# Causal score maxima rebuilt on 64-query quarters: new score units, mask, maxima layout and shift-row transfers

A Trainium2 kernel in raw Bass, reviewed for correctness before it was run.

## The reference

~~~python
import numpy as np
import jax
import jax.numpy as jnp
def _softmax(x, axis=-1):
    return jax.nn.softmax(x, axis=axis)
def _gelu(x):
    return jax.nn.gelu(x, approximate=True)
def _silu(x):
    return jax.nn.silu(x)
def _sigmoid(x):
    return jax.nn.sigmoid(x)
def _layernorm(x, axis=-1, eps=1e-05):
    m = jnp.mean(x, axis=axis, keepdims=True)
    v = jnp.var(x, axis=axis, keepdims=True)
    return (x - m) / jnp.sqrt(v + eps)
def _scatter_add(tgt, idx, src, axis=0):
    return tgt.at[idx].add(src)
def _segment_sum(src, seg, n):
    return jax.ops.segment_sum(src, seg, n)
kernel_name = 'mk_sandwich_d1_jaxref_r8_51b853'
def setup_inputs(seed: int=0):
    np.random.seed(seed)
    _w = jnp.asarray
    def _L0_attn_setup():
        import jax, jax.numpy as jnp
        import numpy as np
        import math
        D_MODEL = 128
        NUM_HEADS = 16
        D_HEAD = D_MODEL // NUM_HEADS
        BATCH = 4
        SEQ = 256
        def _trunc_normal(key, shape, sd):
            return sd * jax.random.truncated_normal(key, -3.0, 3.0, shape, dtype=jnp.float32)
        key = jax.random.key(seed)
        kx, kq, kk, kv, ko = jax.random.split(key, 5)
        sd = (2.0 / (NUM_HEADS * D_HEAD + D_MODEL)) ** 0.5
        x = jax.random.normal(kx, (BATCH, SEQ, D_MODEL), dtype=jnp.float32)
        WQ = _trunc_normal(kq, (NUM_HEADS, D_HEAD, D_MODEL), sd)
        WK = _trunc_normal(kk, (NUM_HEADS, D_HEAD, D_MODEL), sd)
        WV = _trunc_normal(kv, (NUM_HEADS, D_HEAD, D_MODEL), sd)
        WO = _trunc_normal(ko, (NUM_HEADS, D_MODEL, D_HEAD), sd)
        return {'x': x, 'WQ': WQ, 'WK': WK, 'WV': WV, 'WO': WO}
    _L0_attn_in = _L0_attn_setup()
    def _L0_ffn_setup():
        import jax, jax.numpy as jnp
        import numpy as np
        E, D, F = (8, 128, 512)
        B, S = (4, 256)
        def _layernorm(x, g, b, eps=1e-05):
            mu = jnp.mean(x, axis=-1, keepdims=True)
            var = jnp.var(x, axis=-1, keepdims=True)
            return (x - mu) * jax.lax.rsqrt(var + eps) * g + b
        key = jax.random.key(seed)
        ks = jax.random.split(key, 5)
        return {'input_features': jax.random.normal(ks[0], (B, S, D), jnp.float32), 'centroids': jax.random.normal(ks[1], (E, D), jnp.float32) * 0.1, 'ln_g': jnp.ones((E, D), jnp.float32), 'ln_b': jnp.zeros((E, D), jnp.float32), 'w1': jax.random.normal(ks[2], (E, F, D), jnp.float32) * (1.0 / np.sqrt(D).astype(np.float32)), 'b1': jnp.zeros((E, F), jnp.float32), 'w2': jax.random.normal(ks[3], (E, D, F), jnp.float32) * (1.0 / np.sqrt(F).astype(np.float32)), 'b2': jnp.zeros((E, D), jnp.float32)}
    _L0_ffn_in = _L0_ffn_setup()
    _d = {'L0_attn_x': _L0_attn_in['x'], 'L0_attn_WQ': _L0_attn_in['WQ'], 'L0_attn_WK': _L0_attn_in['WK'], 'L0_attn_WV': _L0_attn_in['WV'], 'L0_attn_WO': _L0_attn_in['WO'], 'L0_ffn_centroids': _L0_ffn_in['centroids'], 'L0_ffn_ln_g': _L0_ffn_in['ln_g'], 'L0_ffn_ln_b': _L0_ffn_in['ln_b'], 'L0_ffn_w1': _L0_ffn_in['w1'], 'L0_ffn_b1': _L0_ffn_in['b1'], 'L0_ffn_w2': _L0_ffn_in['w2'], 'L0_ffn_b2': _L0_ffn_in['b2']}
    _x0 = _d['L0_attn_x']
    _d['L0_attn_x'] = jax.random.normal(jax.random.fold_in(jax.random.key(seed), 1), (16, 256, 128), dtype=_x0.dtype)
    del _x0
    return _d
def reference(L0_attn_x, L0_attn_WQ, L0_attn_WK, L0_attn_WV, L0_attn_WO, L0_ffn_centroids, L0_ffn_ln_g, L0_ffn_ln_b, L0_ffn_w1, L0_ffn_b1, L0_ffn_w2, L0_ffn_b2):
    def _L0_attn_ref(x, WQ, WK, WV, WO):
        import jax, jax.numpy as jnp
        import numpy as np
        import math
        D_MODEL = 128
        NUM_HEADS = 16
        D_HEAD = D_MODEL // NUM_HEADS
        BATCH = 4
        SEQ = 256
        def _trunc_normal(key, shape, sd):
            return sd * jax.random.truncated_normal(key, -3.0, 3.0, shape, dtype=jnp.float32)
        Q = jnp.einsum('bsd,hkd->bhsk', x, WQ)
        K = jnp.einsum('bsd,hkd->bhsk', x, WK)
        V = jnp.einsum('bsd,hkd->bhsk', x, WV)
        d_k = Q.shape[-1]
        scores = jnp.einsum('bhqd,bhkd->bhqk', Q, K) / math.sqrt(d_k)
        seq_len = x.shape[-2]
        causal = jnp.tril(jnp.ones((seq_len, seq_len), dtype=bool))
        scores = jnp.where(causal, scores, -jnp.inf)
        probs = jax.nn.softmax(scores, axis=-1)
        attn = jnp.einsum('bhqk,bhkv->bhqv', probs, V)
        return jnp.einsum('bhsv,hdv->bsd', attn, WO)
    def _L0_ffn_ref(input_features, centroids, ln_g, ln_b, w1, b1, w2, b2):
        import jax, jax.numpy as jnp
        import numpy as np
        E, D, F = (8, 128, 512)
        B, S = (4, 256)
        def _layernorm(x, g, b, eps=1e-05):
            mu = jnp.mean(x, axis=-1, keepdims=True)
            var = jnp.var(x, axis=-1, keepdims=True)
            return (x - mu) * jax.lax.rsqrt(var + eps) * g + b
        Bf, Sf, Df = input_features.shape
        x = input_features.reshape(-1, Df)
        aff = x @ centroids.T
        assign = jnp.argmax(aff, axis=1)
        order = jnp.argsort(assign)
        xs = x[order]
        es = assign[order]
        alpha = jax.nn.sigmoid(jnp.take_along_axis(aff[order], es[:, None], axis=1))
        nE = centroids.shape[0]
        y = jnp.zeros_like(xs)
        for e in range(nE):
            h = _layernorm(xs, ln_g[e], ln_b[e])
            h = jax.nn.relu(h @ w1[e].T + b1[e])
            ye = xs + h @ w2[e].T + b2[e]
            y = y + jnp.where((es == e)[:, None], ye, 0.0)
        out_sorted = alpha * y + (1.0 - alpha) * xs
        inv = jnp.argsort(order)
        return out_sorted[inv].reshape(Bf, Sf, Df)
    x = L0_attn_x
    x = x + _layernorm(_L0_attn_ref(_layernorm(x, axis=-1), L0_attn_WQ, L0_attn_WK, L0_attn_WV, L0_attn_WO), axis=-1)
    x = x + _layernorm(_L0_ffn_ref(_layernorm(x, axis=-1), L0_ffn_centroids, L0_ffn_ln_g, L0_ffn_ln_b, L0_ffn_w1, L0_ffn_b1, L0_ffn_w2, L0_ffn_b2), axis=-1)
    return x
_drawn_inputs = setup_inputs
def setup_inputs(seed=0):
    import zlib
    import numpy as np
    out = dict(_drawn_inputs(seed))
    spreads = {'L0_ffn_ln_g': (1.0, 0.2),
     'L0_ffn_ln_b': (0.0, 0.368),
     'L0_ffn_b1': (0.0, 0.375),
     'L0_ffn_b2': (0.0, 0.271)}
    factors = {}
    for name, (base, spread) in spreads.items():
        noise = np.random.default_rng([zlib.crc32(name.encode()), seed]).standard_normal(out[name].shape)
        drawn = base * np.exp(spread * noise) if base else spread * noise
        out[name] = jnp.asarray(drawn.astype(out[name].dtype))
    for name, factor in factors.items():
        out[name] = (out[name] * factor).astype(out[name].dtype)
    return out
~~~

## The kernel before

This version passed the check below.

Parts that the change does not touch are left out, as marked.

~~~python
from contextlib import ExitStack
import numpy as np
import concourse.bass as bass
from concourse import mybir
ALU = mybir.AluOpType
ACT = mybir.ActivationFunctionType
AX_X = mybir.AxisListType.X
F32 = mybir.dt.float32
BF16 = mybir.dt.bfloat16
I32 = mybir.dt.int32
U32 = mybir.dt.uint32
P = 128
EPS = 1e-5
NEG = -1e30
class Nth:
    def __init__(self, k):
        self.k = k
    def plus(self, n):
        return Nth(self.k + n)
    def times(self, a, b=0):
        return a * self.k + b
    def turns(self, ring, a, b=0):
# ... lines 23 to 30 left out
def sandwich_kernel(nc, x, attn_w, w1x, w2t, b2, cent_t, out):
    B, SEQ, D = x.shape
    NH = 16
    DH = D // NH
    E = w1x.shape[0]
    F = w2t.shape[1] // E
    NT = B * SEQ // P
    FC = F // P
    FX = F + 2 + FC
    assert w1x.shape[2] == FX
    NG = NH // 4
    SCALE = float(DH) ** -0.5
    ST = NT + E - 1
    TOK, GATE, EPSV, BIAS, RSTD, GAIN = range(D, D + 6)
    ROW = D + 6
    CAP = (NT + 1) * P
    BASE = P * P
    assert (E - 1) * (NT + 1) + NT - P <= 2 * P
    assert D == P and SEQ == 2 * P and B % 2 == 0
    RING = 3
    UB, XR, OR, WR, ZR = 3, 14, 4, 4, 4
    LEAD = 4
    NPAIR = 6
    SHIFT = P - 2
    xs_dram = nc.dram_tensor("xs_rows", (E * CAP + P, ROW), F32, kind="Internal").ap()
    qk_dram = nc.dram_tensor("qk_parts", (RING, 2, 3, DH, NH, SEQ), BF16, kind="Internal").ap()
    with ExitStack() as ctx:
        def sb(name, shape, dt=F32):
            return ctx.enter_context(nc.sbuf_tensor(name, shape, dt))
        def ps(name, shape, dt=F32):
            return ctx.enter_context(nc.psum_tensor(name, shape, dt))
        def sem(name):
            return ctx.enter_context(nc.semaphore(name))
        wat = sb("wat", [P, 4, D])
        w1s = sb("w1s", [P, WR, FX])
        w2_tab = sb("w2_tab", [P, E * FC * D])
        b2_tab = sb("b2_tab", [P, E * D])
        cent = sb("cent", [P, E])
        ident = sb("ident", [P, P])
        identb = sb("identb", [P, P], BF16)
        causal = sb("causal", [P, 4, P], BF16)
        before = sb("before", [P, P])
        beforeb = sb("beforeb", [P, P], BF16)
        ones = sb("ones", [P, P])
        onesb = sb("onesb", [P, P], BF16)
        mhalf = sb("mhalf", [P, NT])
        x_all = sb("x_all", [P, NT, D])
        pay = sb("pay", [P, RING, 2, ROW])
        fill = sb("fill", [P, ROW])
        fill_at = sb("fill_at", [P, 1], I32)
        mvx = sb("mvx", [P, NT, 2])
        vex = sb("vex", [P, NT])
        rsx = sb("rsx", [P, NT])
        nbx = sb("nbx", [P, NT])
        stx = sb("stx", [P, NT, 6])
        xn = sb("xn", [P, RING, 2, D])
        xnT = sb("xnT", [P, RING, SEQ])
        qkp = sb("qkp", [P, RING, 6, SEQ], BF16)
        res1 = sb("res1", [P, 2, SEQ])
        aug = sb("aug", [P, 2 * RING * NH * SEQ], BF16)
        augv = aug[:, :].rearrange("p (s r h t) -> p s r h t", s=2, r=RING, h=NH)
        qaug, kaug = augv[:, 0], augv[:, 1]
        nmf = sb("nmf", [P, RING, NH, 2])
        nmp = sb("nmp", [P, RING, 2, 2, 16], BF16)
        nmT = sb("nmT", [32, RING, 2, P], BF16)
        vaug = sb("vaug", [P, RING, 2, NH, 32])
        p0 = sb("p0", [P, 2, 4, SEQ])
        p1 = sb("p1", [P, 2, 4, P])
        oT = sb("oT", [P, 2, SEQ])
        rden = sb("rden", [P, 2 * NH])
        on = sb("on", [P, 2, NH, DH])
        onT = sb("onT", [P, SEQ])
        yb = sb("yb", [P, RING, 2, D])
        st_ln = sb("st_ln", [P, 2, 2, 6])
        mv_y = sb("mv_y", [P, 2, 2])
# ... lines 106 to 142 left out
        def carve(table, *shapes):
# ... lines 144 to 146 left out
            for shape in shapes:
# ... lines 148 to 153 left out
                views.append(view)
                at += n
            return views
        (xs,) = carve(x_all, (XR, ROW))
        nh, nT, hs, zb, zf, zn, zo = carve(vaug, (2, D), (2, P), (2, FC, P), (2, D), (ZR, D), (2, D), (OR, D))
        stz = sb("stz", [P, 2, 6])
        mvz = sb("mvz", [P, ZR, 2])
        vez = sb("vez", [P, ZR])
        rsz = sb("rsz", [P, ZR])
        nbz = sb("nbz", [P, ZR])
        S = ps("S", [P, 2, 512])
        ST0 = ps("ST0", [P, 4, SEQ])
        ST1 = ps("ST1", [P, 4, P])
        O = ps("O", [P, 2, SEQ])
        MA = ps("MA", [P, 512])
        MB = ps("MB", [P, 512])
        names = ("w_attn w_cent w_ffn x_in x_next x_rest qzero kone ids_r consts pmem vmem vones "
                 "st_x agg_x ve_x rs_x nb_x xn_r xnT_r xnT_d qk_r hi_d r1_d mid_d parts_d "
                 "v_r v_d s_r red nm_hi nm_d shT_r sh_d st0_r st1_r exp0 exp1 sel0 sel1 pv o_ev "
                 "otr_r rden_d on_d onT_r onT_d y_r y_d "
                 "ln_st ln_ag ln_ve ln_rs x2_d fT_r wo_st wo_ag wo_d cm_r cm_d am_d fT_d ar_r ar_d id_in "
                 "ln_sh chosen ex_d al_p al_d run_d pw_d pf_d pos_d total_r tl ends_d rt pads "
                 "nh_d xsT_r nT_d h_r ha_d hd_d z_r zb_d zf_d st_z agg_z ve_z rs_z nb_z zn_d zo_d").split()
        s = {n: sem(n) for n in names}
        qk_w = [sem(f"qk_w{p}") for p in range(RING)]
        aug_in = [sem(f"aug_in{p}") for p in range(RING)]
        sh_in = [sem(f"sh_in{h}") for h in (0, 1)]
        FIRST_SCAT = (UB + 1 - 2) % RING
        scat = [sem(f"scat{p}") for p in range(RING)]
        w1_in = [sem(f"w1_in{p}") for p in range(WR)]
        xs_in = [sem(f"xs_in{p}") for p in range(XR)]
        out_s = [sem(f"out_s{p}") for p in range(OR)]
        STATS = [(0, 2), (2, 2 * RING), (2 * RING, 4 * RING), (4 * RING, NT // 2 + 2 * RING), (NT // 2 + 2 * RING, NT)]
        block = ctx.enter_context(nc.Block())
        LAST = B - 1
        def part(p, c):
            return qkp[:, p, c:6 - c:5 - 2 * c, :]
        def vgroups(p):
            return vaug[:, p].rearrange("p t (a o j) n -> p (t a) o j n", o=2, j=4)
        NA = FC // 2
        def hidden(p, c):
            if c < NA:
                return S[:, p, c * P:(c + 1) * P]
            return ST0[:, 2 * p:2 * p + 2].rearrange("p a n -> p (a n)")[:, (c - NA) * P:(c - NA + 1) * P]
        def iterations(eng, step):
            for i in range(B + 4):
                step(Nth(i))
        def tiles(eng, step):
            for k in range(-3, ST + 5):
                step(Nth(k))
        def tile(t, stage):
            n = t.plus(stage)
            return n if 0 <= n.k < ST else None
        def column(t, n):
            return w1s[:, t.slot(WR), F + n:F + n + 1]
        def expert(eng, t):
            return eng.value_load(t.pick(eidx)[0:1], min_val=0, max_val=E - 1)
        def at(i, stage):
            b = i.plus(stage)
            return b if 0 <= b.k <= LAST else None
        def pad(eng, experts):
            for e in experts:
                end = eng.value_load(ends[0:1, e:e + 1], min_val=e * CAP, max_val=(e + 1) * CAP - P)
                eng.dma_start(xs_dram[bass.ds(end, P), :], fill[:, :]).then_inc(s["pads"], 16)
        @block.sync
        def _(sp):
# ... lines 220 to 224 left out
            def parts_out(b):
                p = b.slot(RING)
                sp.wait_ge(s["parts_d"], b.times(1, 1))
                if b.follows(RING):
                    sp.wait_ge(aug_in[p], b.turns(RING, 96))
                sp.dma_start(qk_dram[p].rearrange("s c d h t -> (d h) (s c) t"), qkp[:, p]).then_inc(qk_w[p], 16)
            def parts_in(b):
# ... lines 232 to 236 left out
                for n in (3, 2, 1):
                    rows = n * DH
                    sp.dma_start(qaug[row:row + rows, p], qk_dram[p, 0, 0:n].rearrange("c d h t -> (c d) h t"))\
                        .then_inc(aug_in[p], 16)
                    sp.dma_start(kaug[row:row + rows, p], qk_dram[p, 1, 3 - n:3].rearrange("c d h t -> (c d) h t"))\
                        .then_inc(aug_in[p], 16)
                    row += rows
            def shift(b, half):
                p = b.slot(RING)
                sp.wait_ge(s["sh_d"], b.times(2, half + 1))
                if b.follows(RING):
                    sp.wait_ge(s["st1_r"], b.times(NG, -NG * (RING - 1)))
                sp.dma_start(qaug[SHIFT:P, p, 8 * half:8 * half + 8].rearrange("c h (q t) -> c (h q) t", t=P),
                             nmT[:, p, half]).then_inc(sh_in[half], 16)
            parts_out(Nth(0))
            sp.wait_ge(s["qzero"], 1)
            sp.wait_ge(s["kone"], 1)
            parts_in(Nth(0))
            parts_out(Nth(1))
            sp.wait_ge(s["qzero"], 3)
            sp.wait_ge(s["kone"], 3)
            parts_in(Nth(1))
            shift(Nth(0), 0)
            def step(i):
                if b := at(i, 0):
                    shift(b, 1)
                if b := at(i, 2):
                    parts_out(b)
                if b := at(i, 2):
                    parts_in(b)
                if b := at(i, 1):
                    shift(b, 0)
                if i.k <= UB or B + 1 - E + UB < i.k <= B:
# ... lines 270 to 312 left out
        def _(pool):
            g = nc.gpsimd
            two_ones = float(np.array([0x3F803F80], np.uint32).view(np.float32)[0])
            g.memset(ident[:, :], 0.0).then_inc(s["pmem"], 1)
            g.memset(mhalf[:, :], -0.5).then_inc(s["consts"], 1)
            pool.wait_ge(s["pmem"], 1)
            g.affine_select(out=ident[:, :], in_=ident[:, :], compare_op=ALU.not_equal, fill=1.0, base=0,
                            pattern=[[-1, P]], channel_multiplier=1).then_inc(s["consts"], 1)
            def power_x(n):
                lo, hi = STATS[n]
                pool.wait_ge(s["ve_x"], n + 1)
                g.tensor_tensor(rsx[:, lo:hi], vex[:, lo:hi], mhalf[:, lo:hi], op=ALU.pow).then_inc(s["rs_x"], 1)
            pool.wait_ge(s["consts"], 2)
            power_x(0)
            power_x(1)
            g.memset(kaug[:, 0].bitcast(F32), two_ones).then_inc(s["kone"], 1)
            def low(b):
                p = b.slot(RING)
                pool.wait_ge(s["mid_d"], b.times(1, 1))
                if b.follows(RING):
                    pool.wait_ge(qk_w[p], b.turns(RING, 16))
                g.tensor_tensor(part(p, 2), res1[:, :, :], part(p, 1), op=ALU.subtract).then_inc(s["parts_d"], 1)
            def select(i, gr):
                v = p0[:, gr % 2, :, 0:P]
                pool.wait_ge(s["exp0"], i.times(NG, gr + 1))
                g.affine_select(out=v, in_=v, compare_op=ALU.is_ge, fill=0.0, base=0,
                                pattern=[[0, 4], [1, P]], channel_multiplier=-1).then_inc(s["sel0"], 1)
                pool.wait_ge(s["exp1"], i.times(NG, gr + 1))
                v = p1[:, gr % 2]
                g.affine_select(out=v, in_=v, compare_op=ALU.is_ge, fill=0.0, base=0,
                                pattern=[[0, 4], [1, P]], channel_multiplier=-1).then_inc(s["sel1"], 1)
            def power(b, n):
                pool.wait_ge(s["ln_ve"], b.times(2, n + 1))
                if n == 0:
                    ins = g.tensor_tensor(rs_y[:, :], ve_y[:, :], mhalf[:, 0:2], op=ALU.pow)
                else:
                    ins = g.tensor_tensor(pay[:, b.slot(RING), :, RSTD:RSTD + 2], ve_x2[:, :, :],
                                          mhalf[:, 0:4].rearrange("p (t n) -> p t n", n=2), op=ALU.pow)
                ins.then_inc(s["ln_rs"], 1)
            def number(b):
                pool.wait_ge(s["x2_d"], b.times(1, 1))
                g.tensor_copy(pay[:, b.slot(RING), :, TOK].bitcast(I32), b.pick(tokid, 2, 2)).then_inc(s["id_in"], 1)
            def scatter(b, t):
                p = b.slot(RING)
                if t == 0:
                    pool.wait_ge(s["ln_sh"], b.times(1, 1))
                    pool.wait_ge(s["id_in"], b.times(1, 1))
                    pool.wait_ge(s["al_d"], b.times(1, 1))
                    pool.wait_ge(s["pos_d"], b.times(1, 1))
                g.indirect_dma_start(out=xs_dram, out_offset=bass.IndirectOffsetOnAxis(ap=pos[:, p, t:t + 1].bitcast(U32), axis=0),
                                     in_=pay[:, p, t, :], in_offset=None).then_inc(scat[p], 16)
            low(Nth(0))
            g.memset(causal[:, :, :], 0.0).then_inc(s["pmem"], 1)
            g.memset(before[:, :], 1.0).then_inc(s["pmem"], 1)
            g.memset(ones[:, :], 1.0).then_inc(s["consts"], 1)
            g.tensor_copy(identb[:, :], ident[:, :]).then_inc(s["consts"], 1)
            pool.wait_ge(s["pmem"], 3)
            g.affine_select(out=causal[:, :, :], in_=causal[:, :, :], compare_op=ALU.is_ge, fill=NEG, base=0,
                            pattern=[[0, 4], [-1, P]], channel_multiplier=1).then_inc(s["consts"], 1)
            g.affine_select(out=before[:, :], in_=before[:, :], compare_op=ALU.is_gt, fill=0.0, base=0,
                            pattern=[[1, P]], channel_multiplier=-1).then_inc(s["consts"], 1)
            g.memset(kaug[:, 1].bitcast(F32), two_ones).then_inc(s["kone"], 1)
            g.memset(kaug[:, 2].bitcast(F32), two_ones).then_inc(s["kone"], 1)
            low(Nth(1))
            power_x(2)
            g.iota(tokid[:, :], [[P, NT]], base=0, channel_multiplier=1).then_inc(s["ids_r"], 1)
            g.memset(fill[:, :], 0.0).then_inc(s["ids_r"], 1)
            g.iota(fill_at[:, :], [[0, 1]], base=E * CAP, channel_multiplier=1).then_inc(s["ids_r"], 1)
            for table, by, base in ((down, -1, E), (steps, P, 0), (slots, 1, 0), (starts, CAP, -BASE), (run0, CAP // P, -P)):
                g.iota(table[:, :], [[by, table.shape[-1]]], base=base, channel_multiplier=0,
                       allow_small_or_imprecise_dtypes=True).then_inc(s["consts"], 1)
            pool.wait_ge(s["consts"], 11)
            for table, by in ((run[:, 0], run0), (beforeb, before), (onesb, ones)):
                g.tensor_copy(table[:, :], by[:, :]).then_inc(s["consts"], 1)
            pool.wait_ge(s["ids_r"], 3)
            g.iota(fill[:, TOK:TOK + 1].bitcast(I32), [[0, 1]], base=NT * P, channel_multiplier=1).then_inc(s["ids_r"], 1)
            g.memset(fill[:, EPSV:EPSV + 1], 1.0).then_inc(s["ids_r"], 1)
            pool.wait_ge(s["ids_r"], 5)
            g.indirect_dma_start(out=xs_dram, out_offset=bass.IndirectOffsetOnAxis(ap=fill_at[:, 0:1].bitcast(U32), axis=0),
                                 in_=fill[:, :], in_offset=None).then_inc(scat[FIRST_SCAT], 16)
            low(Nth(2))
            def step(i):
# ... lines 395 to 437 left out
        def _(act):
            a = nc.scalar
            def xnT_out(b):
                p = b.slot(RING)
                act.wait_ge(s["xnT_r"], b.times(1, 1))
                if b.follows(RING):
                    act.wait_ge(s["v_r"], b.times(1, 1 - RING))
                a.activation(xnT[:, p], MA[:, 0:SEQ], ACT.Copy).then_inc(s["xnT_d"], 1)
            def high(b):
                p = b.slot(RING)
                act.wait_ge(s["qk_r"], b.times(1, 1))
                if b.follows(RING):
                    act.wait_ge(qk_w[p], b.turns(RING, 16))
                a.activation(part(p, 0), MB[:, :].rearrange("p (s t) -> p s t", s=2), ACT.Copy).then_inc(s["hi_d"], 1)
            def middle(b):
                p = b.slot(RING)
                act.wait_ge(s["r1_d"], b.times(1, 1))
                a.activation(part(p, 1), res1[:, :, :], ACT.Copy).then_inc(s["mid_d"], 1)
            def shift_out(b, half):
                act.wait_ge(s["shT_r"], b.times(2, half + 1))
                if b.follows(RING):
                    act.wait_ge(sh_in[half], b.times(16, 16 * (1 - RING)))
                p = b.slot(RING)
                a.activation(nmT[:, p, half], (MA, MB)[half][:, 0:P // 2].bitcast(BF16)[0:32, 0:P], ACT.Copy).then_inc(s["sh_d"], 1)
            def v_out(b):
                p = b.slot(RING)
# ... lines 464 to 485 left out
            def onT_out(i):
                act.wait_ge(s["onT_r"], i.times(1, 1))
                if i.follows(1):
                    act.wait_ge(s["y_r"], i.times(1))
                a.activation(onT[:, :], MA[:, 0:SEQ], ACT.Copy).then_inc(s["onT_d"], 1)
            def y_out(i):
                act.wait_ge(s["y_r"], i.times(1, 1))
                if i.follows(RING):
                    act.wait_ge(s["x2_d"], i.times(1, 1 - RING))
                a.activation(yb[:, i.slot(RING)], MA[:, 0:SEQ].rearrange("p (t d) -> p t d", t=2), ACT.Copy).then_inc(s["y_d"], 1)
            def fT_out(i):
                act.wait_ge(s["fT_r"], i.times(1, 1))
                if i.follows(1):
                    act.wait_ge(s["ar_r"], i.times(1))
                a.activation(fT[:, :, :], MA[:, 0:SEQ].rearrange("p (t n) -> p t n", t=2), ACT.Copy).then_inc(s["fT_d"], 1)
            def affinities_and_ranks_out(n, ln, last):
                act.wait_ge(s["ar_r"], n.times(1, 1))
# ... lines 503 to 510 left out
            def normalise_x(b):
                n = next(n for n, (lo, hi) in enumerate(STATS) if lo <= 2 * b.k < hi)
                act.wait_ge(s["nb_x"], n - 1)
                act.wait_ge(s["xnT_r"], b.times(1, 1 - RING))
                for t in (0, 1):
                    src = b.pick(x_all, 1, 2, t).rearrange("p o d -> p (o d)")
                    last = a.activation(xn[:, b.slot(RING), t], src, ACT.Identity, scale=b.pick(rsx, 1, 2, t),
                                        bias=b.pick(nbx, 1, 2, t))
                last.then_inc(s["xn_r"], 1)
            for n in (0, 1):
                xnT_out(Nth(n))
# ... lines 522 to 616 left out
        def _(pe):
# ... lines 618 to 622 left out
            def transpose_x(b):
                take_m(0)
                pe.wait_ge(s["xn_r"], b.times(1, 1))
                for t in (0, 1):
                    last = nc.tensor.transpose(MA[:, t * P:(t + 1) * P], xn[:, b.slot(RING), t], ident[:, :])
                last.then_inc(s["xnT_r"], 1)
                m_free[0] = [("xnT_d", b.times(1, 1))]
            def project_qk(b):
                take_m(1)
                pe.wait_ge(s["xnT_d"], b.times(1, 1))
                for w in (0, 1):
                    last = mm(MB[:, w * SEQ:(w + 1) * SEQ], wat[:, w], xnT[:, b.slot(RING)], start=True, stop=True)
                last.then_inc(s["qk_r"], 1)
                m_free[1] = [("hi_d", b.times(1, 1)), ("r1_d", b.times(1, 1))]
            def project_v(b):
                take_m(1)
                for t in (0, 1):
                    last = mm(MB[:, t * P:(t + 1) * P], xnT[:, b.slot(RING), t * P:(t + 1) * P], wat[:, 2],
                              start=True, stop=True)
                last.then_inc(s["v_r"], 1)
                m_free[1] = [("v_d", b.times(1, 1))]
            def transpose_shift(b, half):
                take_m(half)
                pe.wait_ge(s["nm_d"], b.times(2, half + 1))
                nc.tensor.transpose((MA, MB)[half][:, 0:P // 2].bitcast(BF16)[0:32, 0:P],
                                    nmp[:, b.slot(RING), half].rearrange("p c r -> p (c r)"), identb[:, :]).then_inc(s["shT_r"], 1)
                m_free[half] = [("sh_d", b.times(2, half + 1))]
            def scores_by_query(b, gr, u):
                p = b.slot(RING)
                n = 3 * gr + u
                if n == 0:
                    pe.wait_ge(aug_in[p], b.turns(RING, 96, 96))
                if b.k > 0 or n >= 2:
                    pe.wait_ge(s["red"], b.times(12, n - 1))
                bank = S[:, n % 2]
                q, k = qaug[0:SHIFT, p], kaug[0:SHIFT, p]
                if u == 0:
                    mm(bank, identb[:, :], causal[:, :, :], start=True, stop=False)
                    for j in range(4):
                        h = 4 * gr + j
                        last = mm(bank[:, j * P:(j + 1) * P], q[:, h, 0:P], k[:, h, 0:P], start=False, stop=(j == 3))
                else:
                    mm(bank.rearrange("p (j c n) -> p j c n", j=2, c=2)[:, :, 1], identb[:, :], causal[:, 0:2],
                       start=True, stop=False)
                    for j in range(2):
                        h = 4 * gr + 2 * (u - 1) + j
                        for kb in (0, 1):
                            last = mm(bank[:, j * SEQ + kb * P:j * SEQ + (kb + 1) * P], q[:, h, P:SEQ],
                                      k[:, h, kb * P:(kb + 1) * P], start=False, stop=(j == 1 and kb == 1))
                last.then_inc(s["s_r"], 1)
            def scores_near(i, gr):
                p = i.slot(RING)
                if gr % 2 == 0:
                    pe.wait_ge(sh_in[gr // 2], i.times(16, 16))
                if i.k > 0 or gr > 0:
                    pe.wait_ge(s["exp0"], i.times(NG, gr))
                for j in range(4):
                    h = 4 * gr + j
                    last = mm(ST0[:, j], kaug[:, p, h, 0:P], qaug[:, p, h], start=True, stop=True)
                last.then_inc(s["st0_r"], 1)
            def scores_far(i, gr):
                p = i.slot(RING)
# ... lines 685 to 736 left out
            def centroid_sums():
                take_m(1)
                pe.wait_ge(s["w_cent"], 16)
                mm(MB[:, 0:E], ones[:, :], cent[:, :], start=True, stop=True).then_inc(s["cm_r"], 1)
                m_free[1] = [("cm_d", 1)]
            def affinities_and_ranks(n, ln, last):
# ... lines 743 to 747 left out
                if last:
                    pe.wait_ge(s["run_d"], last.times(2, 2))
                    rank_m = MB[:, 2 * E:4 * E].rearrange("p (t e) -> p t e", e=E)
                    mm(rank_m, beforeb[:, :], last.pick(hot, 2, 2), start=True, stop=False)
                    ins = mm(rank_m, onesb[:, :], last.pick(run, 2, 2), start=False, stop=True)
                ins.then_inc(s["ar_r"], 1)
                m_free[1] = [("ar_d", n.times(1, 1))]
            pe.wait_ge(s["consts"], 2)
            pe.wait_ge(s["w_attn"], 16)
            for n in (0, 1):
                transpose_x(Nth(n))
                project_qk(Nth(n))
                if n == 0:
                    project_v(Nth(n))
            transpose_x(Nth(2))
            pe.wait_ge(s["consts"], 6)
            for gr in range(NG):
                for u in range(3):
                    scores_by_query(Nth(0), gr, u)
                if gr == 1:
                    transpose_shift(Nth(0), 0)
                if gr == 2:
                    project_qk(Nth(2))
            def step(i):
                t, new, nxt, old, l2, ln, last = (at(i, n) for n in (0, 3, 1, -1, -2, -3, -4))
                for gr in range(NG):
                    if t:
                        scores_near(t, gr)
                    if nxt:
                        scores_by_query(nxt, gr, 0)
                    if gr == 0 and l2:
                        project_o(l2)
                    if gr == 1 and old:
                        transpose_o(old)
                    if gr == 2 and i.k == 1:
# ... lines 783 to 810 left out
            take_m(0)
            mm(MA[:, 0:E], onesb[:, :], run[:, NT], start=True, stop=True).then_inc(s["total_r"], 1)
            pe.wait_ge(s["rt"], 1)
            pe.wait_ge(s["w_ffn"], 16 * (E + 1))
# ... lines 815 to 821 left out
            def up(t):
# ... lines 823 to 825 left out
                for c in range(FC):
                    if t.follows(2) and c in (0, NA):
                        pe.wait_ge(s["hd_d" if c else "ha_d"], t.times(1, -1))
                    last = mm(hidden(p, c), w1s[:, t.slot(WR), c * P:(c + 1) * P], nT[:, p], start=True, stop=True)
                    if c in (NA - 1, FC - 1):
# ... lines 831 to 853 left out
        def _(dve):
            v = nc.vector
            def ones_of_values(p):
                v.memset(vgroups(p)[:, :, 0, :, DH:DH + 1], 1.0)
                v.memset(vgroups(p)[:, :, 1, :, 16 + DH:17 + DH], 1.0).then_inc(s["vones"], 1)
            def x_stats(n, k=None):
                lo, hi = STATS[n]
                if k is not None:
                    lo, hi = lo + k, min(lo + k + 1, hi)
                for t in range(lo, hi):
                    ins = v.bn_stats(stx[:, t], x_all[:, t])
                    if t == STATS[n][1] - 1:
                        ins.then_inc(s["st_x"], 1)
            def x_variance(n):
                lo, hi = STATS[n]
                dve.wait_ge(s["st_x"], n + 1)
                for t in range(lo, hi):
                    last = v.bn_aggr(mvx[:, t], stx[:, t])
                last.then_inc(s["agg_x"], 1)
                dve.wait_ge(s["agg_x"], n + 1)
                v.tensor_scalar_add(vex[:, lo:hi], mvx[:, lo:hi, 1], EPS).then_inc(s["ve_x"], 1)
            v.memset(qaug[:, 0].bitcast(F32), 0.0).then_inc(s["qzero"], 1)
            dve.wait_ge(s["x_in"], 16)
            x_stats(0)
            x_variance(0)
            def x_bias(n):
                lo, hi = STATS[n]
                dve.wait_ge(s["rs_x"], n + 1)
                v.scalar_tensor_tensor(out=nbx[:, lo:hi], in0=mvx[:, lo:hi, 0], scalar=-1.0, in1=rsx[:, lo:hi],
                                       op0=ALU.mult, op1=ALU.mult).then_inc(s["nb_x"], 1)
            def normalise_x(b):
                p = b.slot(RING)
                for t in (0, 1):
                    src = b.pick(x_all, 1, 2, t).rearrange("p o d -> p (o d)")
                    last = v.tensor_scalar(xn[:, p, t], src, b.pick(mvx, 1, 2, t)[:, :, 0], b.pick(rsx, 1, 2, t),
                                           ALU.subtract, ALU.mult)
                last.then_inc(s["xn_r"], 1)
            def residue(b):
                dve.wait_ge(s["hi_d"], b.times(1, 1))
                if b.follows(1):
                    dve.wait_ge(s["parts_d"], b.times(1))
                v.tensor_tensor(res1[:, :, :], MB[:, :].rearrange("p (s t) -> p s t", s=2), part(b.slot(RING), 0),
                                ALU.subtract).then_inc(s["r1_d"], 1)
            def maxima(b, gr, u):
                p = b.slot(RING)
                n = 3 * gr + u
                dve.wait_ge(s["s_r"], b.times(12, n + 1))
                if u == 0:
                    dst, k = nmf[:, p, 4 * gr:4 * gr + 4, 0], 4
                else:
                    dst, k = nmf[:, p, 4 * gr + 2 * (u - 1):4 * gr + 2 * u, 1], 2
                v.tensor_reduce(dst, S[:, n % 2].rearrange("p (j n) -> p j n", j=k), op=ALU.max, axis=AX_X,
                                negate=True).then_inc(s["red"], 1)
            def maxima_and_stats(i, b, gr, u):
                maxima(b, gr, u)
                if i.k < 2:
                    x_stats(i.k + 3, 3 * gr + u)
            def shift_parts(b, half):
                p = b.slot(RING)
                src = nmf[:, p, 8 * half:8 * half + 8].rearrange("p h q -> p (h q)")
                dve.wait_ge(s["red"], b.times(12, 6 * half + 6))
                if b.follows(RING):
                    dve.wait_ge(s["shT_r"], b.times(2, half + 1 - 2 * RING))
                v.tensor_copy(nmp[:, p, half, 0], src).then_inc(s["nm_hi"], 1)
                dve.wait_ge(s["nm_hi"], b.times(2, half + 1))
                v.tensor_tensor(nmp[:, p, half, 1], src, nmp[:, p, half, 0], ALU.subtract).then_inc(s["nm_d"], 1)
            def divide(i):
                mo = MB[:, :].rearrange("p (h n) -> p h n", n=16)
                dve.wait_ge(s["otr_r"], i.times(1, 1))
                v.reciprocal(rden[:, :], mo[:, :, DH]).then_inc(s["rden_d"], 1)
                dve.wait_ge(s["rden_d"], i.times(1, 1))
                if i.follows(1):
                    dve.wait_ge(s["onT_r"], i.times(1))
                v.tensor_tensor(on[:, :, :, :].rearrange("p b h d -> p (b h) d"), mo[:, :, 0:DH],
                                rden[:, :].unsqueeze(2).to_broadcast([P, 2 * NH, DH]), ALU.mult).then_inc(s["on_d"], 1)
            def centre_wo(n):
                if n == 0:
# ... lines 931 to 979 left out
            def choose(b, n):
                if n == 0:
                    dve.wait_ge(s["ar_d"], b.times(1, 1))
                    v.tensor_reduce(b.pick(amax, 2, 2), b.pick(aff, 2, 2), op=ALU.max, axis=AX_X).then_inc(s["chosen"], 1)
                    return
                dve.wait_ge(s["chosen"], b.times(4, n))
# ... lines 986 to 996 left out
                last.then_inc(s["chosen"], 1)
            def count(b, t):
                if t == 0:
                    dve.wait_ge(s["chosen"], b.times(4, 4))
# ... lines 1001 to 1023 left out
            def place(b, n):
# ... lines 1025 to 1028 left out
                if n == 1:
                    dve.wait_ge(s["pw_d"], b.times(1, 1))
                    v.tensor_reduce(b.pick(posf, 2, 2), b.pick(posw, 2, 2), op=ALU.add, axis=AX_X).then_inc(s["pf_d"], 1)
                if n == 2:
                    dve.wait_ge(s["pf_d"], b.times(1, 1))
                    v.tensor_scalar(pos[:, b.slot(RING)], b.pick(posf, 2, 2), float(BASE), None, ALU.add).then_inc(s["pos_d"], 1)
            dve.wait_ge(s["rs_x"], 1)
            normalise_x(Nth(0))
            dve.wait_ge(s["x_next"], 16)
            x_stats(1)
            x_variance(1)
            v.memset(vaug[:, 0], 0.0).then_inc(s["vmem"], 1)
            dve.wait_ge(s["vmem"], 1)
            ones_of_values(0)
            dve.wait_ge(s["rs_x"], 2)
            normalise_x(Nth(1))
            residue(Nth(0))
            v.memset(qaug[:, 1].bitcast(F32), 0.0).then_inc(s["qzero"], 1)
            v.memset(qaug[:, 2].bitcast(F32), 0.0).then_inc(s["qzero"], 1)
            residue(Nth(1))
            normalise_x(Nth(2))
            dve.wait_ge(s["x_rest"], 16)
            x_stats(2)
            x_variance(2)
            v.memset(vaug[:, 1], 0.0)
            v.memset(vaug[:, 2], 0.0).then_inc(s["vmem"], 1)
            dve.wait_ge(s["vmem"], 2)
            ones_of_values(1)
            ones_of_values(2)
            for gr in range(NG):
                for u in range(3):
                    maxima(Nth(0), gr, u)
                if gr % 2:
                    shift_parts(Nth(0), gr // 2)
                if gr == 2:
                    residue(Nth(2))
            x_bias(2)
            def step(i):
                new, nxt, old = at(i, 3), at(i, 1), at(i, -1)
                l2, l3, l4 = at(i, -2), at(i, -3), at(i, -4)
                if nxt:
                    maxima_and_stats(i, nxt, 0, 0)
                if nxt:
# ... lines 1072 to 1083 left out
                    maxima_and_stats(i, nxt, 1, 1)
                if l2:
                    ln_variance(l2, 0)
                if l4:
                    alphas(l4, 0)
                if old:
                    divide(old)
                if l4:
                    alphas(l4, 1)
                if nxt:
                    maxima_and_stats(i, nxt, 1, 2)
                if nxt:
                    maxima_and_stats(i, nxt, 2, 0)
                    shift_parts(nxt, 0)
                if l2:
                    add_y(l2)
                if nxt:
                    maxima_and_stats(i, nxt, 2, 1)
                if l2:
                    ln_stats(l2, 1)
                if l4:
                    place(l4, 0)
                if i.k == 1:
                    centre_centroids()
                if l3:
                    choose(l3, 0)
# ... lines 1110 to 1237 left out
def kernel(L0_attn_x, L0_attn_WQ, L0_attn_WK, L0_attn_WV, L0_attn_WO, L0_ffn_centroids, L0_ffn_ln_g, L0_ffn_ln_b,
# ... lines 1239 to 1255 left out
    for name, value in arrays.items():
        value = np.ascontiguousarray(value)
        ins[f"in_{name}"] = value
        args[name] = nc.dram_tensor(f"in_{name}", value.shape, mybir.dt.from_np(value.dtype), kind="ExternalInput").ap()
    out = nc.dram_tensor("out_x", tuple(L0_attn_x.shape), F32, kind="ExternalOutput").ap()
# ... lines 1261 to 1263 left out
~~~

## The change

The pass that finds each query's maximum score now works on quarters of 64 queries, so keys above the causal diagonal are mostly never multiplied. Two groups of four heads share a PSUM bank, one on partitions 0-63 and the other on 64-127, which cuts the units per batch from 12 to 10. The diagonal blocks are masked by one identity matmul at the end of each unit, using a [P, 4, 64] mask copied from a triangle. The negated maxima are stored by half, pair and quarter, and after the transpose they go to the two shift rows of `qaug` in one transfer for each head group.

~~~diff
--- before.py
+++ after.py
@@ -46,8 +46,10 @@
     CAP = (NT + 1) * P
     BASE = P * P
     assert (E - 1) * (NT + 1) + NT - P <= 2 * P
     assert D == P and SEQ == 2 * P and B % 2 == 0
+    QB = P // 2
+    UNITS = 10
     RING = 3
     UB, XR, OR, WR, ZR = 3, 14, 4, 4, 4
     LEAD = 4
     NPAIR = 6
@@ -67,9 +69,10 @@
         b2_tab = sb("b2_tab", [P, E * D])
         cent = sb("cent", [P, E])
         ident = sb("ident", [P, P])
         identb = sb("identb", [P, P], BF16)
-        causal = sb("causal", [P, 4, P], BF16)
+        causal = sb("causal", [P, 4, QB], BF16)
+        triangle = sb("triangle", [P, P], BF16)
         before = sb("before", [P, P])
         beforeb = sb("beforeb", [P, P], BF16)
         ones = sb("ones", [P, P])
         onesb = sb("onesb", [P, P], BF16)
@@ -89,9 +92,9 @@
         res1 = sb("res1", [P, 2, SEQ])
         aug = sb("aug", [P, 2 * RING * NH * SEQ], BF16)
         augv = aug[:, :].rearrange("p (s r h t) -> p s r h t", s=2, r=RING, h=NH)
         qaug, kaug = augv[:, 0], augv[:, 1]
-        nmf = sb("nmf", [P, RING, NH, 2])
+        nmf = sb("nmf", [P, RING, 2, 4, 4])
         nmp = sb("nmp", [P, RING, 2, 2, 16], BF16)
         nmT = sb("nmT", [32, RING, 2, P], BF16)
         vaug = sb("vaug", [P, RING, 2, NH, 32])
         p0 = sb("p0", [P, 2, 4, SEQ])
@@ -167,9 +170,9 @@
         O = ps("O", [P, 2, SEQ])
         MA = ps("MA", [P, 512])
         MB = ps("MB", [P, 512])
         names = ("w_attn w_cent w_ffn x_in x_next x_rest qzero kone ids_r consts pmem vmem vones "
-                 "st_x agg_x ve_x rs_x nb_x xn_r xnT_r xnT_d qk_r hi_d r1_d mid_d parts_d "
+                 "mask_d st_x agg_x ve_x rs_x nb_x xn_r xnT_r xnT_d qk_r hi_d r1_d mid_d parts_d "
                  "v_r v_d s_r red nm_hi nm_d shT_r sh_d st0_r st1_r exp0 exp1 sel0 sel1 pv o_ev "
                  "otr_r rden_d on_d onT_r onT_d y_r y_d "
                  "ln_st ln_ag ln_ve ln_rs x2_d fT_r wo_st wo_ag wo_d cm_r cm_d am_d fT_d ar_r ar_d id_in "
                  "ln_sh chosen ex_d al_p al_d run_d pw_d pf_d pos_d total_r tl ends_d rt pads "
@@ -194,8 +197,12 @@
         def hidden(p, c):
             if c < NA:
                 return S[:, p, c * P:(c + 1) * P]
             return ST0[:, 2 * p:2 * p + 2].rearrange("p a n -> p (a n)")[:, (c - NA) * P:(c - NA + 1) * P]
+        def unit(gr, u):
+            return 5 * (gr // 2) + 3 * (gr % 2) + u
+        def units(gr):
+            return 2 if gr % 2 else 3
         def iterations(eng, step):
             for i in range(B + 4):
                 step(Nth(i))
         def tiles(eng, step):
@@ -245,10 +252,12 @@
                 p = b.slot(RING)
                 sp.wait_ge(s["sh_d"], b.times(2, half + 1))
                 if b.follows(RING):
                     sp.wait_ge(s["st1_r"], b.times(NG, -NG * (RING - 1)))
-                sp.dma_start(qaug[SHIFT:P, p, 8 * half:8 * half + 8].rearrange("c h (q t) -> c (h q) t", t=P),
-                             nmT[:, p, half]).then_inc(sh_in[half], 16)
+                for h in (0, 1):
+                    at = 8 * half + 4 * h
+                    sp.dma_start(qaug[SHIFT:P, p, at:at + 4].rearrange("c h (j t) -> c (h j) t", t=QB),
+                                 nmT[:, p, half, QB * h:QB * h + QB]).then_inc(sh_in[half], 16)
             parts_out(Nth(0))
             sp.wait_ge(s["qzero"], 1)
             sp.wait_ge(s["kone"], 1)
             parts_in(Nth(0))
@@ -361,15 +370,15 @@
                     pool.wait_ge(s["pos_d"], b.times(1, 1))
                 g.indirect_dma_start(out=xs_dram, out_offset=bass.IndirectOffsetOnAxis(ap=pos[:, p, t:t + 1].bitcast(U32), axis=0),
                                      in_=pay[:, p, t, :], in_offset=None).then_inc(scat[p], 16)
             low(Nth(0))
-            g.memset(causal[:, :, :], 0.0).then_inc(s["pmem"], 1)
+            g.memset(triangle[:, :], 0.0).then_inc(s["pmem"], 1)
             g.memset(before[:, :], 1.0).then_inc(s["pmem"], 1)
             g.memset(ones[:, :], 1.0).then_inc(s["consts"], 1)
             g.tensor_copy(identb[:, :], ident[:, :]).then_inc(s["consts"], 1)
             pool.wait_ge(s["pmem"], 3)
-            g.affine_select(out=causal[:, :, :], in_=causal[:, :, :], compare_op=ALU.is_ge, fill=NEG, base=0,
-                            pattern=[[0, 4], [-1, P]], channel_multiplier=1).then_inc(s["consts"], 1)
+            g.affine_select(out=triangle[:, :], in_=triangle[:, :], compare_op=ALU.is_ge, fill=NEG, base=0,
+                            pattern=[[-1, P]], channel_multiplier=1).then_inc(s["consts"], 1)
             g.affine_select(out=before[:, :], in_=before[:, :], compare_op=ALU.is_gt, fill=0.0, base=0,
                             pattern=[[1, P]], channel_multiplier=-1).then_inc(s["consts"], 1)
             g.memset(kaug[:, 1].bitcast(F32), two_ones).then_inc(s["kone"], 1)
             g.memset(kaug[:, 2].bitcast(F32), two_ones).then_inc(s["kone"], 1)
@@ -647,30 +656,38 @@
                 nc.tensor.transpose((MA, MB)[half][:, 0:P // 2].bitcast(BF16)[0:32, 0:P],
                                     nmp[:, b.slot(RING), half].rearrange("p c r -> p (c r)"), identb[:, :]).then_inc(s["shT_r"], 1)
                 m_free[half] = [("sh_d", b.times(2, half + 1))]
             def scores_by_query(b, gr, u):
-                p = b.slot(RING)
-                n = 3 * gr + u
+                if u >= units(gr):
+                    return
+                p, n = b.slot(RING), unit(gr, u)
+                half, kind = n // 5, n % 5
                 if n == 0:
                     pe.wait_ge(aug_in[p], b.turns(RING, 96, 96))
                 if b.k > 0 or n >= 2:
-                    pe.wait_ge(s["red"], b.times(12, n - 1))
+                    pe.wait_ge(s["red"], b.times(UNITS, n - 1))
                 bank = S[:, n % 2]
                 q, k = qaug[0:SHIFT, p], kaug[0:SHIFT, p]
-                if u == 0:
-                    mm(bank, identb[:, :], causal[:, :, :], start=True, stop=False)
-                    for j in range(4):
-                        h = 4 * gr + j
-                        last = mm(bank[:, j * P:(j + 1) * P], q[:, h, 0:P], k[:, h, 0:P], start=False, stop=(j == 3))
+                def score(pair, quarter, col):
+                    keys = QB * (quarter + 1)
+                    for h in (0, 1):
+                        head = 8 * half + 4 * h + pair
+                        mm(bank[QB * h:QB * h + QB, col:col + keys], q[:, head, QB * quarter:QB * quarter + QB],
+                           k[:, head, 0:keys], start=(col == 0), stop=False)
+                if kind < 2:
+                    for r in (0, 1):
+                        score(2 * kind + r, 3, 2 * P * r)
+                    masked, blocks = bank.rearrange("p (r n) -> p r n", r=2)[:, :, 3 * QB:4 * QB], 2
+                elif kind == 2:
+                    for r in range(4):
+                        score(r, 1, P * r)
+                    masked, blocks = bank.rearrange("p (r n) -> p r n", r=4)[:, :, QB:P], 4
                 else:
-                    mm(bank.rearrange("p (j c n) -> p j c n", j=2, c=2)[:, :, 1], identb[:, :], causal[:, 0:2],
-                       start=True, stop=False)
-                    for j in range(2):
-                        h = 4 * gr + 2 * (u - 1) + j
-                        for kb in (0, 1):
-                            last = mm(bank[:, j * SEQ + kb * P:j * SEQ + (kb + 1) * P], q[:, h, P:SEQ],
-                                      k[:, h, kb * P:(kb + 1) * P], start=False, stop=(j == 1 and kb == 1))
-                last.then_inc(s["s_r"], 1)
+                    for r in (0, 1):
+                        score(2 * (kind - 3) + r, 2, 2 * P * r)
+                        score(2 * (kind - 3) + r, 0, 2 * P * r + 3 * QB)
+                    masked, blocks = bank.rearrange("p (r n) -> p r n", r=2)[:, :, 2 * QB:4 * QB], 4
+                mm(masked, identb[:, :], causal[:, 0:blocks], start=False, stop=True).then_inc(s["s_r"], 1)
             def scores_near(i, gr):
                 p = i.slot(RING)
                 if gr % 2 == 0:
                     pe.wait_ge(sh_in[gr // 2], i.times(16, 16))
@@ -760,10 +777,11 @@
                 if n == 0:
                     project_v(Nth(n))
             transpose_x(Nth(2))
             pe.wait_ge(s["consts"], 6)
+            pe.wait_ge(s["mask_d"], 2)
             for gr in range(NG):
-                for u in range(3):
+                for u in range(units(gr)):
                     scores_by_query(Nth(0), gr, u)
                 if gr == 1:
                     transpose_shift(Nth(0), 0)
                 if gr == 2:
@@ -894,25 +912,34 @@
                     dve.wait_ge(s["parts_d"], b.times(1))
                 v.tensor_tensor(res1[:, :, :], MB[:, :].rearrange("p (s t) -> p s t", s=2), part(b.slot(RING), 0),
                                 ALU.subtract).then_inc(s["r1_d"], 1)
             def maxima(b, gr, u):
-                p = b.slot(RING)
-                n = 3 * gr + u
-                dve.wait_ge(s["s_r"], b.times(12, n + 1))
-                if u == 0:
-                    dst, k = nmf[:, p, 4 * gr:4 * gr + 4, 0], 4
+                if u >= units(gr):
+                    return
+                p, n = b.slot(RING), unit(gr, u)
+                half, kind = n // 5, n % 5
+                dve.wait_ge(s["s_r"], b.times(UNITS, n + 1))
+                def most(quarter, first, count, src):
+                    return v.tensor_reduce(nmf[:, p, half, first:first + count, quarter], src, op=ALU.max, axis=AX_X,
+                                           negate=True)
+                if kind == 2:
+                    last = most(1, 0, 4, S[:, n % 2].rearrange("p (r n) -> p r n", r=4))
                 else:
-                    dst, k = nmf[:, p, 4 * gr + 2 * (u - 1):4 * gr + 2 * u, 1], 2
-                v.tensor_reduce(dst, S[:, n % 2].rearrange("p (j n) -> p j n", j=k), op=ALU.max, axis=AX_X,
-                                negate=True).then_inc(s["red"], 1)
+                    two = S[:, n % 2].rearrange("p (r n) -> p r n", r=2)
+                    if kind < 2:
+                        last = most(3, 2 * kind, 2, two)
+                    else:
+                        most(2, 2 * (kind - 3), 2, two[:, :, 0:3 * QB])
+                        last = most(0, 2 * (kind - 3), 2, two[:, :, 3 * QB:4 * QB])
+                last.then_inc(s["red"], 1)
             def maxima_and_stats(i, b, gr, u):
                 maxima(b, gr, u)
-                if i.k < 2:
-                    x_stats(i.k + 3, 3 * gr + u)
+                if i.k < 2 and u < units(gr):
+                    x_stats(i.k + 3, unit(gr, u))
             def shift_parts(b, half):
                 p = b.slot(RING)
-                src = nmf[:, p, 8 * half:8 * half + 8].rearrange("p h q -> p (h q)")
-                dve.wait_ge(s["red"], b.times(12, 6 * half + 6))
+                src = nmf[:, p, half].rearrange("p r j -> p (r j)")
+                dve.wait_ge(s["red"], b.times(UNITS, 5 * half + 5))
                 if b.follows(RING):
                     dve.wait_ge(s["shT_r"], b.times(2, half + 1 - 2 * RING))
                 v.tensor_copy(nmp[:, p, half, 0], src).then_inc(s["nm_hi"], 1)
                 dve.wait_ge(s["nm_hi"], b.times(2, half + 1))
@@ -1042,8 +1069,12 @@
             ones_of_values(0)
             dve.wait_ge(s["rs_x"], 2)
             normalise_x(Nth(1))
             residue(Nth(0))
+            dve.wait_ge(s["consts"], 5)
+            for low_q in (0, QB):
+                v.tensor_copy(causal[low_q:low_q + QB], triangle[low_q:low_q + QB, low_q:low_q + QB].unsqueeze(1)
+                              .to_broadcast([QB, 4, QB])).then_inc(s["mask_d"], 1)
             v.memset(qaug[:, 1].bitcast(F32), 0.0).then_inc(s["qzero"], 1)
             v.memset(qaug[:, 2].bitcast(F32), 0.0).then_inc(s["qzero"], 1)
             residue(Nth(1))
             normalise_x(Nth(2))
@@ -1055,9 +1086,9 @@
             dve.wait_ge(s["vmem"], 2)
             ones_of_values(1)
             ones_of_values(2)
             for gr in range(NG):
-                for u in range(3):
+                for u in range(units(gr)):
                     maxima(Nth(0), gr, u)
                 if gr % 2:
                     shift_parts(Nth(0), gr // 2)
                 if gr == 2:
@@ -1092,10 +1123,10 @@
                     alphas(l4, 1)
                 if nxt:
                     maxima_and_stats(i, nxt, 1, 2)
                 if nxt:
+                    shift_parts(nxt, 0)
                     maxima_and_stats(i, nxt, 2, 0)
-                    shift_parts(nxt, 0)
                 if l2:
                     add_y(l2)
                 if nxt:
                     maxima_and_stats(i, nxt, 2, 1)
~~~

## The check

The check is the build for the chip, then a run in the instruction-level simulator with its race detector on. The run must end, and the outputs must be finite and agree with the reference within bounds. The ways it can end:

A. it passes
B. a data race: two accesses to the same memory (SBUF, PSUM or DRAM) that nothing orders, a PSUM bank conflict among them
C. a semaphore race: a wait that different increments can meet, or an increment or clear that is not ordered with a wait and can change what the wait sees
D. deadlock or hang: instructions wait on each other for ever, whether the build finds the cycle, the simulator stops, or the run times out
E. NaN or inf turns up in an output or on the way
F. wrong values: finite, but they differ from the reference by more than the check allows
G. a read of memory that was never written or still holds another tile's data, or an access out of bounds
H. the build refuses the kernel: no space, an operand or instruction that the hardware rules do not allow, or a check of the builder such as low-precision accumulation
I. the chip stops the program with an error

## The review, before the run

**Shift rows: `sh_in` (least trusted).**
- `shift(b, half)` used to issue one DMA with `.then_inc(sh_in[half], 16)`. It now loops `for h in (0, 1)` and issues two, each adding 16, so one batch adds 32 to `sh_in[half]`.
- Neither waiter changed. `scores_near` still has `pe.wait_ge(sh_in[gr // 2], i.times(16, 16))`. `shift_out` still has `act.wait_ge(sh_in[half], b.times(16, 16 * (1 - RING)))`.
- Trip i=0: TensorE waits for 16, while two transfers issued back to back will bring 32. Either transfer, or partial increments from both, can meet that wait.
- The "DMA: Bandwidth & Descriptors" page of the Trainium skill says that DMAs from one issuing engine do not complete in order. It also says that two in flight on one semaphore can satisfy a wait before either has fully landed.
- The wait happens only at `gr % 2 == 0`. Then `gr=0` reads heads 0-3, written by h=0, and `gr=1` reads heads 4-7, written by h=1. Nothing orders the second write before that read.
- Trip i=1 needs 32, which batch 0 alone supplies. The wait no longer covers batch 1's shift at all.
- The ACT reuse of `nmT` is also loose. At b=4 it needs 32, again supplied by batch 0, while the slot being overwritten belongs to batch 1.
- The correct waits would be `times(32, 32)` and `times(32, 32 * (1 - RING))`. Elsewhere the waits fit: `aug_in` takes six transfers and waits for 96.

**Which report comes first.** The wait at `scores_near(0, 0)` is ambiguous before any unordered read follows it. A detector that checks semaphores reports the wait. One that treats same-queue completions as ordered would report the `qaug` read of heads 4-7 against the second DMA.

**Unit counts: safe.**
- `unit` gives 0-2, 3-4, 5-7, 8-9, and UNITS=10 is even, so bank parity carries across batches.
- PE waits `red >= 10b+n-1`, which frees unit n-2. DVE waits `s_r >= 10b+n+1`.
- Each unit increments each semaphore once. Kinds 3 and 4 reduce twice but increment on the later DVE instruction.
- `shift_parts` waits `10b + 5*half + 5`, and moving it before `maxima(2, 0)` follows unit 4.

**PSUM accumulation: safe.**
- `start=(col == 0)` occurs once for partitions 0-63 and once for 64-127. By the Trainium skill's "PSUM — Partial Sum Buffer" page, each clears only its own quadrants across the bank.
- Later columns have clear bits and are overwritten. The mask then adds only to columns already written.
- Kinds 0-1 use 2×256 columns, kind 2 uses 4×128, and kinds 3-4 use 2×(192+64). Each fills 512.
- Mask columns 192:256, 64:128 and 128:256 match the diagonal blocks. `[P,2,128]` against `[P,4,64]` has equal counts; the old code already mixed shapes in this way.

**Mask construction: safe.** Pool's fifth `consts` increment is the triangle select, and DVE waits for 5. PE waits `mask_d >= 2`. Pool reaches that select after `low(Nth(0))`, whose DVE input `residue(Nth(0))` precedes the DVE wait, so no cycle is visible.

**Layout: safe.** `nmf[64h+t, p, half, pair, quarter]` transposes to row `c*16 + pair*4 + quarter`, column `64h+t`. The DMA view `c (h j) t` with t=64 has the same order, and both sides hold 2048 elements. The local `at` shadows the helper only inside `shift`, which never calls it.

**Numerics: safe.** The maxima cover the same causal keys as before.

**Build.** Output at partition 64 with 64 columns is a legal column position. All operands are inside their tensors.

Chances: A 3%, B 28%, C 60%, D 2%, E 1%, F 3%, G 1%, H 2%, I 0%.

Forecast: C

## The result

The version failed with a semaphore race.

~~~text
SemaphoreRace: PE (I-4157) waits for semaphore $202 sh_in0 >= 16, which can be met by SP (I-79) (incremented it to 16) and also by SP (I-80) (incremented it to 32): on hardware the wait may pass after either.
~~~

## The repair

A later version passed the same check. Against the failing version:

~~~diff
--- before.py
+++ after.py
@@ -459,19 +459,19 @@
                     act.wait_ge(qk_w[p], b.turns(RING, 16))
                 a.activation(part(p, 0), MB[:, :].rearrange("p (s t) -> p s t", s=2), ACT.Copy).then_inc(s["hi_d"], 1)
             def middle(b):
                 p = b.slot(RING)
                 act.wait_ge(s["r1_d"], b.times(1, 1))
                 a.activation(part(p, 1), res1[:, :, :], ACT.Copy).then_inc(s["mid_d"], 1)
             def shift_out(b, half):
                 act.wait_ge(s["shT_r"], b.times(2, half + 1))
                 if b.follows(RING):
-                    act.wait_ge(sh_in[half], b.times(16, 16 * (1 - RING)))
+                    act.wait_ge(sh_in[half], b.times(32, 32 * (1 - RING)))
                 p = b.slot(RING)
                 a.activation(nmT[:, p, half], (MA, MB)[half][:, 0:P // 2].bitcast(BF16)[0:32, 0:P], ACT.Copy).then_inc(s["sh_d"], 1)
             def v_out(b):
                 p = b.slot(RING)
                 act.wait_ge(s["v_r"], b.times(1, 1))
                 if b.follows(RING):
                     act.wait_ge(s["pv"], b.times(NG, NG * (1 - RING)))
                 else:
                     act.wait_ge(s["vones"], p + 1)
@@ -684,19 +684,19 @@
                 else:
                     for r in (0, 1):
                         score(2 * (kind - 3) + r, 2, 2 * P * r)
                         score(2 * (kind - 3) + r, 0, 2 * P * r + 3 * QB)
                     masked, blocks = bank.rearrange("p (r n) -> p r n", r=2)[:, :, 2 * QB:4 * QB], 4
                 mm(masked, identb[:, :], causal[:, 0:blocks], start=False, stop=True).then_inc(s["s_r"], 1)
             def scores_near(i, gr):
                 p = i.slot(RING)
                 if gr % 2 == 0:
-                    pe.wait_ge(sh_in[gr // 2], i.times(16, 16))
+                    pe.wait_ge(sh_in[gr // 2], i.times(32, 32))
                 if i.k > 0 or gr > 0:
                     pe.wait_ge(s["exp0"], i.times(NG, gr))
                 for j in range(4):
                     h = 4 * gr + j
                     last = mm(ST0[:, j], kaug[:, p, h, 0:P], qaug[:, p, h], start=True, stop=True)
                 last.then_inc(s["st0_r"], 1)
             def scores_far(i, gr):
                 p = i.slot(RING)
                 if i.k > 0 or gr > 0:
~~~

## Which parts matter

Each of these was run through the same check:

- only the part of the repair at lines 468 to 468 (from `act.wait_ge(sh_in[half], b.times(16, 16 * (1 - RING)))`) of the failing version: failed with a semaphore race, as before
- only the part of the repair at lines 693 to 693 (from `pe.wait_ge(sh_in[gr // 2], i.times(16, 16))`) of the failing version: passed the check

## Why

**The fault.** `shift(b, half)` used to issue one transfer adding 16 to `sh_in[half]`. The change splits it in two:

`for h in (0, 1):` … `nmT[:, p, half, QB * h:QB * h + QB]).then_inc(sh_in[half], 16)`

One batch now adds 32 to each of `sh_in[0]` and `sh_in[1]`. The consumer in `scores_near` was left at 16 a batch:

`pe.wait_ge(sh_in[gr // 2], i.times(16, 16))`

**How the message comes about.** `i.times(16, 16)` equals 16 only at i=0, so the wait `sh_in0 >= 16` is the one in `scores_near` for batch 0, group 0. The first increments of `sh_in0` come from `shift(Nth(0), 0)`. Its two transfers take the semaphore to 16 and to 32, with no wait between them. These are the two SP instructions in the message. Either may finish first, so passing at 16 does not tell which transfer, if either, has fully landed.

The consumer needs both. The wait runs only when `gr % 2 == 0`. Group 0 then reads heads 0-3 (the h=0 transfer) and group 1 reads heads 4-7 (h=1) with no further wait on `sh_in`. The shortfall grows: trip i=1 waits for 32, which batch 0 alone supplies.

**The repair.** The run with only the `scores_near` line changed passed. The run with only the `shift_out` line changed failed as before. So this line decides it:

`pe.wait_ge(sh_in[gr // 2], i.times(32, 32))`

It is a cure. By trip i, batches 0 to i have issued exactly 32(i+1) for that half. Batch i+1 cannot add to the count early. Its shift needs `red` from units of batch i+1, and TensorE issues those after `scores_near(t, gr)` at gr=0 for half 0 and gr=2 for half 1. Only the full sum meets the wait, so both transfers have landed.

**The other line.** `shift_out` waits `sh_in[half]` before it overwrites the `nmT` slot of batch b-3. With the TensorE line repaired, that wait is already implied. `shift_out(b, half)` first waits for `shT_r`, which follows `nm_d`, which follows `red` for that half of batch b. Those units come after `scores_near(b-1, …)` passed `sh_in >= 32*b`. So both transfers of batch b-3 are done, whether the ACT wait asks for 16(b-2) or 32(b-2). The repaired value makes the line state its own meaning. The check does not need it.

**Not settled.** Only one report is printed. Whether it would also have raised a data race on the `qaug` rows of heads 4-7 is not shown. The `nmf` layout, mask, unit numbering and PSUM groups are in the passing version unchanged, so none of them needed mending for the check to pass.

## On a chip

Yes, it could do harm: TensorE may pass at 16 while a transfer it needs is still in flight and read old contents in the two shift rows of `qaug`. The skill page on DMA says that transfers from one issuing engine need not complete in order, and that two in flight on one semaphore can satisfy a wait before the earlier one has fully landed. How far the output would move is not shown; no chip run is printed.

## The review in hindsight

The review was right, and the deciding step was counting the producer against its consumers: "one batch adds 32 to `sh_in[half]`" beside "Neither waiter changed." It then named the exact wait, i=0 at 16, and gave the values that the repair uses.

It also weighed which report would come first and chose the semaphore race because the ambiguous wait precedes any unordered read. The tool reported that wait.

One omission, not an error: it put the `shift_out` wait on the same footing as the `scores_near` wait ("The correct waits would be `times(32, 32)` and `times(32, 32 * (1 - RING))`"). It did not follow `shT_r` back through `nm_d`, `red` and `s_r` to the TensorE wait. That chain, visible in the printed code, makes the ACT wait redundant once the TensorE line is right. The run with only that line repaired passed.

## What to carry to other kernels

When one DMA is split into several on the same semaphore, recompute every wait on that semaphore, in every engine, as transfers per trip times 16. A threshold that a subset of the transfers in flight can reach does not say which bytes have landed, even when one queue issues them all. Also check that the next trip's transfers cannot start before the wait passes or before the transfers that it counts have landed, because otherwise their increments may fill the count while an earlier transfer is still in flight.
